# A change to a kernel

A Trainium2 kernel in Tile for eight cores. Each change is traced through the code before it is run; then its result is given, and at the end why.

## The inputs

From the reference program:

~~~python
kernel_name = 'mk_prb_d1_jaxref_r8_989fe9'
_drawn_inputs = setup_float32
def setup_float32(seed: int=0):
    np.random.seed(seed)
    _w = jnp.asarray
    def _L0_attn_setup():
        import jax, jax.numpy as jnp
        import numpy as np
        H = 16
        TOPK_RATIO = 0.05
        LN_EPS = 1e-05
        def _layernorm(t, gamma, beta):
            mu = t.mean(-1, keepdims=True)
            var = t.var(-1, keepdims=True)
            return (t - mu) * jax.lax.rsqrt(var + LN_EPS) * gamma + beta
        key = jax.random.key(0)
        ks = jax.random.split(key, 4)
        B, N, C = (2, 256, 128)
        x = jax.random.normal(ks[0], (B, N, C), dtype=jnp.float32)
        Wqkv = jax.random.normal(ks[1], (3 * C, C), dtype=jnp.float32) * (1.0 / np.sqrt(C))
        Wproj = jax.random.normal(ks[2], (C, C), dtype=jnp.float32) * (1.0 / np.sqrt(C))
        return {'x': x, 'Wqkv': Wqkv, 'bqkv': jnp.zeros((3 * C,), jnp.float32), 'q_gamma': jnp.ones((C // H,), jnp.float32), 'q_beta': jnp.zeros((C // H,), jnp.float32), 'k_gamma': jnp.ones((C // H,), jnp.float32), 'k_beta': jnp.zeros((C // H,), jnp.float32), 'alpha': jnp.full((H,), 0.5, jnp.float32), 'Wproj': Wproj, 'bproj': jnp.zeros((C,), jnp.float32)}
    _L0_attn_in = _L0_attn_setup()
    def _L0_ffn_setup():
        import jax, jax.numpy as jnp
        import numpy as np
        NUM_OPS, B, T, D = (8, 8, 64, 128)
        key = jax.random.key(0)
        k1, k2, k3, k4 = jax.random.split(key, 4)
        x = jax.random.normal(k1, (B, T, D), dtype=jnp.float32)
        W = jax.random.normal(k2, (NUM_OPS, D, D), dtype=jnp.float32) * 0.02
        b = jnp.zeros((NUM_OPS, D), dtype=jnp.float32)
        logits = 0.001 * jax.random.normal(k3, (NUM_OPS,), dtype=jnp.float32)
        u = jax.random.uniform(k4, (NUM_OPS,), dtype=jnp.float32, minval=1e-06, maxval=1.0 - 1e-06)
        return {'x': x, 'W': W, 'b': b, 'logits': logits, 'u': u}
    _L0_ffn_in = _L0_ffn_setup()
    _d = {'L0_attn_x': _L0_attn_in['x'], 'L0_attn_Wqkv': _L0_attn_in['Wqkv'], 'L0_attn_bqkv': _L0_attn_in['bqkv'], 'L0_attn_q_gamma': _L0_attn_in['q_gamma'], 'L0_attn_q_beta': _L0_attn_in['q_beta'], 'L0_attn_k_gamma': _L0_attn_in['k_gamma'], 'L0_attn_k_beta': _L0_attn_in['k_beta'], 'L0_attn_alpha': _L0_attn_in['alpha'], 'L0_attn_Wproj': _L0_attn_in['Wproj'], 'L0_attn_bproj': _L0_attn_in['bproj'], 'L0_ffn_W': _L0_ffn_in['W'], 'L0_ffn_b': _L0_ffn_in['b'], 'L0_ffn_logits': _L0_ffn_in['logits'], 'L0_ffn_u': _L0_ffn_in['u']}
    _x0 = _d['L0_attn_x']
    _d['L0_attn_x'] = jax.random.normal(jax.random.fold_in(jax.random.key(0), 1), (32, 256, 128), dtype=_x0.dtype)
    del _x0
    return _d
def setup_float32(seed=0):
    import zlib
    import numpy as np
    out = dict(_drawn_inputs(seed))
    spreads = {'L0_attn_bqkv': (0.0, 0.1),
     'L0_attn_q_gamma': (1.0, 0.2),
     'L0_attn_q_beta': (0.0, 0.1),
     'L0_attn_k_gamma': (1.0, 0.2),
     'L0_attn_k_beta': (0.0, 0.8),
     'L0_attn_alpha': (0.5, 0.6),
     'L0_attn_bproj': (0.0, 0.1),
     'L0_ffn_b': (0.0, 0.1)}
    factors = {}
    for name, (base, spread) in spreads.items():
        noise = np.random.default_rng([zlib.crc32(name.encode()), seed]).standard_normal(out[name].shape)
        drawn = base * np.exp(spread * noise) if base else spread * noise
        out[name] = jnp.asarray(drawn.astype(out[name].dtype))
    for name, factor in factors.items():
        out[name] = (out[name] * factor).astype(out[name].dtype)
    return out
def setup_inputs():
    return {k: jnp.asarray(v).astype(jnp.bfloat16) for k, v in setup_float32(0).items()}
~~~

## The kernel

This version passes the check below.

~~~python
import itertools
import numpy as np
import ml_dtypes
import concourse.bass as bass
from concourse import mybir
F32, F16, BF16, F32R = mybir.dt.float32, mybir.dt.float16, mybir.dt.bfloat16, mybir.dt.float32r
ALU = mybir.AluOpType
AF = mybir.ActivationFunctionType
AX = mybir.AxisListType
NB = 4
SCALE = 1.0 / float(np.sqrt(8.0))
EPS = 1e-5
def input_shard_spec():
    return {"L0_attn_x": (("core_a", "core_b", "hbm"), None, None)}
def kernel(tc, ins, outs):
    nc = tc.nc
    V, A, G, T, S = nc.vector, nc.scalar, nc.gpsimd, nc.tensor, nc.sync
    x, out = ins["L0_attn_x"], outs[0]
    blk = (np.arange(128)[:, None] // 8 == np.arange(128)[None, :] // 8).astype(np.float32)
    eye = np.eye(128, dtype=np.float32)
    sel = np.zeros((128, 4, 128), np.float32)
    for g in range(4):
        for j in range(4):
            for d in range(8):
                sel[32 * g + 8 * j + d, j, 32 * g + d] = 1.0
    selq = sel.copy()
    for g in range(4):
        selq[:, :, 32 * g + 16:32 * g + 24] = sel[:, :, 32 * g:32 * g + 8]
    one_rows = np.zeros((128, 1), np.float32)
    for g in range(4):
        one_rows[32 * g + 8:32 * g + 11] = 1.0
    c16 = nc.inline_tensor(np.concatenate([eye, eye - blk / 8, blk], 1).astype(np.float16), name="c16")
    cs16 = nc.inline_tensor(np.stack([sel, selq], 1).reshape(128, 1024).astype(np.float16), name="cs16")
    c32 = nc.inline_tensor(np.concatenate([one_rows, np.tile(np.arange(8, dtype=np.float32), (128, 1))], 1), name="c32")
    pad = np.zeros((128, 3, 4, 32), np.float32)
    for j in range(4):
        for a, val in enumerate((1.0, 2e-8, 1e-8)):
            pad[:, a, j, 8 * j:8 * j + 8] = val
    cbf = nc.inline_tensor(pad.reshape(128, 384).astype(ml_dtypes.bfloat16), name="cbf")
    with (
        tc.sbuf_pool(name="const", bufs=1) as cp,
        tc.sbuf_pool(name="batch", bufs=2) as bp,
        tc.sbuf_pool(name="work", bufs=4) as wp,
        tc.psum_pool(name="ps", bufs=1) as pp,
    ):
        xts = [cp.tile([128, 2, 128], BF16, name=f"xt{b}") for b in range(NB)]
        S.dma_start(out=xts[0][:], in_=x[0].rearrange("(p t) c -> p t c", t=2))
        wq = cp.tile([128, 3, 128], BF16, name="wq")
        A.dma_start(out=wq[:], in_=ins["L0_attn_Wqkv"].rearrange("(s o) c -> o s c", s=3))
        k16 = cp.tile([128, 3, 128], F16, name="k16")
        S.dma_start(out=k16[:], in_=c16[:, :].rearrange("p (a b) -> p a b", a=3))
        ident, cmat, bmask = k16[:, 0, :], k16[:, 1, :], k16[:, 2, :]
        A.preload_act_table_set("natural_log_exp_and_others")
        rw = cp.tile([1, 640], BF16, name="rw")
        off, o = {}, 0
        for nm in ("L0_attn_bqkv", "L0_attn_q_gamma", "L0_attn_k_gamma", "L0_attn_q_beta", "L0_attn_k_beta",
                   "L0_attn_alpha", "L0_attn_bproj", "L0_ffn_logits", "L0_ffn_u"):
            n = ins[nm].shape[0]
            off[nm] = (o, n)
            o += n
        def row(nm, lo=0, n=None):
            a, m = off[nm]
            return rw[0:1, a + lo:a + lo + (m if n is None else n)]
        def load_row(eng, nm):
            eng.dma_start(out=row(nm), in_=ins[nm][:].unsqueeze(0))
        load_row(S, "L0_attn_bqkv")
        bavg = cp.tile([128, 128], F32R, name="bavg")
        kc32 = cp.tile([128, 9], F32, name="kc32")
        for nm in ("L0_attn_k_gamma", "L0_attn_k_beta", "L0_attn_q_gamma", "L0_attn_q_beta"):
            load_row(S, nm)
        S.dma_start(out=kc32[:], in_=c32[:, :])
        onerow, iota = kc32[:, 0:1], kc32[:, 1:9]
        ksel = cp.tile([128, 2, 4, 128], F16, name="ksel")
        S.dma_start(out=ksel[:], in_=cs16[:, :].rearrange("p (a j c) -> p a j c", a=2, j=4))
        S.dma_start(out=xts[1][:], in_=x[1].rearrange("(p t) c -> p t c", t=2))
        wp_ = cp.tile([128, 128], BF16, name="wp_")
        S.dma_start(out=wp_[:], in_=ins["L0_attn_Wproj"][:, :])
        load_row(S, "L0_attn_alpha")
        onesp = cp.tile([128, 3, 4, 32], BF16, name="onesp")
        S.dma_start(out=onesp[:], in_=cbf[:, :].rearrange("p (a j c) -> p a j c", a=3, j=4))
        for nm in ("L0_ffn_logits", "L0_ffn_u", "L0_attn_bproj"):
            load_row(S, nm)
        wb = cp.tile([128, 8, 128], BF16, name="wb")
        S.dma_start(out=wb[:], in_=ins["L0_ffn_W"].rearrange("n d e -> d n e"))
        fb = cp.tile([8, 128], BF16, name="fb")
        S.dma_start(out=fb[:], in_=ins["L0_ffn_b"][:, :])
        for b in range(2, NB):
            S.dma_start(out=xts[b][:], in_=x[b].rearrange("(p t) c -> p t c", t=2))
        epst = cp.tile([128, 1], F32, name="epst")
        V.memset(epst[:], EPS)
        onec = cp.tile([128, 1], F32, name="onec")
        V.memset(onec[:], 1.0)
        ones = cp.tile([1, 256], BF16, name="ones")
        V.memset(ones[:], 1.0)
        KP = [cp.tile([128, 4, 256], F16, name=f"KP{b}") for b in range(NB)]
        QP = [cp.tile([128, 4, 256], F16, name=f"QP{b}") for b in range(NB)]
        QTM = [cp.tile([128, 2, 4, 4, 32], F16, name=f"QTM{b}") for b in range(2)]
        VP = [cp.tile([128, 2, 16, 32], BF16, name=f"VP{b}") for b in range(2)]
        VS = [cp.tile([128, 2, 132], BF16, name=f"VS{b}") for b in range(2)]
        KE = [[cp.tile([128, 4, 256], F16, name=f"KE{b}{g}") for g in range(4)] for b in range(2)]
        KT = [[cp.tile([128, 4, 256], F16, name=f"KT{b}{g}") for g in range(4)] for b in range(2)]
        KD = [[cp.tile([128, 4, 128], F16, name=f"KD{b}{g}") for g in range(4)] for b in range(2)]
        KN = [cp.tile([128, 4, 128], F16, name=f"KN{b}") for b in range(2)]
        B8 = [cp.tile([128, 2, 4, 9], F32, name=f"B8{b}") for b in range(3)]
        for t_ in B8:
            V.memset(t_[:], 3.0e38)
        idr = cp.tile([128, 2, 128], F32R, name="idr")
        def zero(t_):
            G.memset(t_[:].rearrange("p j n -> p (j n)").bitcast(F32), 0.0)
        for b in range(2):
            for ts_ in (KE, KD, KT):
                for t_ in ts_[b]:
                    zero(t_)
            G.memset(QTM[b][:], 0.0)
            G.memset(VP[b][:], 0.0)
            G.memset(VS[b][:], 1.0)
        wqk = cp.tile([128, 256], F16, name="wqk")
        bqk = cp.tile([128, 2], BF16, name="bqk")
        bqc = cp.tile([128, 2], F32, name="bqc")
        bqr = cp.tile([1, 256], F16, name="bqr")
        wv = cp.tile([128, 128], BF16, name="wv")
        gb = cp.tile([128, 4], F32, name="gb")
        pw = pp.tile([128, 512], F32, name="pw", tag="st", bufs=3)
        pc = pp.tile([128, 16], F32, name="pc", tag="st", bufs=3)
        pb = pp.tile([1, 256], F32, name="pb", tag="sc", bufs=3)
        def first_consts():
            T.matmul(pw[:, 0:128], lhsT=wq[:, 0, :], rhs=cmat, start=True, stop=True)
            T.matmul(pw[:, 128:256], lhsT=wq[:, 1, :], rhs=cmat, start=True, stop=True)
            T.matmul(pw[:, 256:384], lhsT=wq[:, 2, :], rhs=ident, start=True, stop=True)
            for i in range(2):
                T.matmul(pc[:, i:i + 1], lhsT=row("L0_attn_bqkv", 128 * i, 128), rhs=ones[0:1, 0:1], start=True, stop=True)
            A.copy(out=wqk[:], in_=pw[:, 0:256])
            A.copy(out=bqk[:], in_=pc[:, 0:2])
            A.activation(bavg[:], bmask, AF.Copy, scale=0.125)
        def more_consts():
            T.matmul(pc[:, 8:10], lhsT=cmat, rhs=bqk[:], start=True, stop=True)
            A.copy(out=bqc[:], in_=pc[:, 8:10])
            rx = cp.tile([1, 4, 16, 8], BF16, name="rx")
            V.tensor_copy(rx[:], row("L0_attn_q_gamma", 0, 32).rearrange("p (i d) -> p i d", i=4).unsqueeze(2).to_broadcast([1, 4, 16, 8]))
            for i in range(4):
                T.matmul(pc[:, 2 + i:3 + i], lhsT=rx[0:1, i].rearrange("p a d -> p (a d)"), rhs=ones[0:1, 0:1], start=True, stop=True)
            V.tensor_copy(gb[:], pc[:, 2:6])
        def more_consts2():
            for i, c in enumerate((1.0, -1.0)):
                A.activation(idr[:, i, :], ident, AF.Copy, scale=c)
            A.copy(out=wv[:], in_=pw[:, 256:384])
            for i in range(2):
                T.matmul(pb[:, 128 * i:128 * i + 128], lhsT=bqk[:, i:i + 1], rhs=cmat, start=True, stop=True)
            A.copy(out=bqr[:], in_=pb[:])
        late = {}
        def late_consts():
            pw2 = pp.tile([128, 512], F32, name="ms", tag="ms", bufs=1)
            T.matmul(pw2[:, 0:128], lhsT=wp_[:], rhs=ident, start=True, stop=True)
            wpt = cp.tile([128, 128], BF16, name="wpt")
            A.copy(out=wpt[:], in_=pw2[:, 0:128])
            al = cp.tile([128, 6], F32, name="al")
            ax = cp.tile([1, 16, 8], BF16, name="ax")
            G.tensor_copy(ax[:], row("L0_attn_alpha").unsqueeze(2).to_broadcast([1, 16, 8]))
            yield
            pa = pp.tile([128, 32], F32, name="pa", tag="ms", bufs=1)
            T.matmul(pa[:, 0:1], lhsT=ax[:].rearrange("p a d -> p (a d)"), rhs=ones[0:1, 0:1], start=True, stop=True)
            T.matmul(pa[:, 8:16], lhsT=ones[:, 0:128], rhs=row("L0_ffn_logits"), start=True, stop=True)
            T.matmul(pa[:, 16:24], lhsT=ones[:, 0:128], rhs=row("L0_ffn_u"), start=True, stop=True)
            lu = cp.tile([128, 2, 8], F32, name="lu")
            A.copy(out=lu[:].rearrange("p a b -> p (a b)"), in_=pa[:, 8:24])
            alb = cp.tile([128, 1], F32, name="alb")
            A.copy(out=alb[:], in_=pa[:, 0:1])
            yield
            A.activation(al[:, 0:1], alb[:], AF.Abs)
            A.activation(al[:, 2:3], alb[:], AF.Sign)
            A.activation(al[:, 1:2], al[:, 0:1], AF.Exp, scale=-1.0)
            lnu = cp.tile([128, 8], F32, name="lnu")
            A.activation(lnu[:], lu[:, 1, :], AF.Ln)
            lm = cp.tile([128, 8], F32, name="lm")
            V.max(out=lm[:], in_=lu[:, 0, :])
            yield
            G.tensor_scalar(al[:, 1:2], al[:, 1:2], 1.0, 0.0, op0=ALU.mult, op1=ALU.add)
            A.activation(al[:, 3:4], al[:, 1:2], AF.Ln, bias=onec[:])
            A.activation(al[:, 3:4], al[:, 3:4], AF.Exp, scale=-1.0)
            el = cp.tile([128, 8], F32, name="el")
            A.activation(el[:], lu[:, 0, :], AF.Exp, bias=lm[:, 0:1], scale=-1.0)
            yield
            G.tensor_scalar(al[:, 3:4], al[:, 3:4], -0.5, al[:, 2:3], op0=ALU.add, op1=ALU.mult)
            G.tensor_scalar(al[:, 4:5], al[:, 3:4], 1.0, 0.5, op0=ALU.mult, op1=ALU.add)
            G.tensor_scalar(al[:, 5:6], al[:, 3:4], -1.0, 0.5, op0=ALU.mult, op1=ALU.add)
            late.update(wpt=wpt, a=al[:, 4:5], na=al[:, 5:6])
            sc = cp.tile([128, 8], F32, name="sc")
            G.tensor_tensor(sc[:], el[:], lnu[:], op=ALU.mult)
            yield
            yield
            sm = cp.tile([128, 8], F32, name="sm")
            V.max(out=sm[:], in_=sc[:])
            si = cp.tile([128, 8], mybir.dt.uint32, name="si")
            V.max_index(out=si[:], in_max=sm[:], in_values=sc[:])
            yield
            sif = cp.tile([128, 1], F32, name="sif")
            V.tensor_copy(sif[:], si[:, 0:1])
            yield
            oh = cp.tile([128, 8], F32, name="oh")
            V.tensor_scalar(oh[:], iota, sif[:], None, op0=ALU.is_equal)
            oh16 = cp.tile([128, 8], F16, name="oh16")
            V.tensor_scalar(oh16[:], iota, sif[:], None, op0=ALU.is_equal)
            yield
            po = pp.tile([8, 128], F16, name="po", tag="ms", bufs=1)
            T.transpose(po[:], oh16[:], ident)
            ohT = cp.tile([8, 128], BF16, name="ohT")
            A.copy(out=ohT[:], in_=po[:])
            wsel = cp.tile([128, 128], F32, name="wsel")
            wtmp = cp.tile([128, 128], F32, name="wtmp")
            G.tensor_scalar(wsel[:], wb[:, 0, :], oh[:, 0:1], 1.0, op0=ALU.mult, op1=ALU.mult)
            for i in range(1, 8):
                yield
                G.tensor_scalar(wtmp[:], wb[:, i, :], oh[:, i:i + 1], 1.0, op0=ALU.mult, op1=ALU.mult)
                G.tensor_tensor(wsel[:], wsel[:], wtmp[:], op=ALU.add)
            wf = cp.tile([128, 128], BF16, name="wf")
            G.tensor_copy(wf[:], wsel[:])
            late.update(wf=wf, ohT=ohT)
        st = {}
        every = [cp.tile([128, 8, 256], BF16, name=f"every{b}") for b in range(NB)]
        def prologue(b):
            s = st[b] = {}
            xt = xts[b]
            E0 = b == 0
            bs = bp.tile([128, 2, 6], F32, name="bs")
            mv = bp.tile([128, 2, 2], F32, name="mv")
            for t in range(2):
                V.bn_stats(out=bs[:, t, :], in_=xt[:, t, :])
            for t in range(2):
                V.bn_aggr(out=mv[:, t, :], in_=bs[:, t, :])
            yield
            rs = bp.tile([128, 2], F32, name="rs")
            A.activation(rs[:], mv[:, :, 1], AF.Ln, bias=epst[:])
            A.activation(rs[:], rs[:], AF.Exp, scale=-0.5)
            yield
            nm = bp.tile([128, 2], F32, name="nm")
            V.scalar_tensor_tensor(nm[:], mv[:, :, 0], -1.0, rs[:], op0=ALU.mult, op1=ALU.mult)
            xn = bp.tile([128, 2, 128], F16, name="xn")
            for t in range(2):
                (V if E0 else G).tensor_scalar(xn[:, t, :], xt[:, t, :], rs[:, t:t + 1], nm[:, t:t + 1], op0=ALU.mult, op1=ALU.add)
            yield
            pt = pp.tile([128, 2, 128], F16, name="pt", tag="ms", bufs=1)
            xnT = s["xnT"] = bp.tile([128, 256], F16, name="xnT", bufs=4)
            for t in range(2):
                T.transpose(pt[:, t, :], xn[:, t, :], ident)
            A.copy(out=xnT[:], in_=pt[:])
            yield
            pq = pp.tile([128, 2, 256], F32, name="pq", tag="ms", bufs=1)
            sq = bp.tile([128, 2, 256], F32R, name="sq", bufs=1)
            rq = bp.tile([128, 2, 256], F32, name="rq", bufs=1)
            qn = bp.tile([128, 2, 256], F32, name="qn", bufs=1)
            qk = bp.tile([128, 2, 256], F16, name="qk")
            def affine(eng, i):
                eng.tensor_scalar(qk[:, i, :], qn[:, i, :], gb[:, i:i + 1], gb[:, 2 + i:3 + i], op0=ALU.mult, op1=ALU.add)
            if E0:
                for i in (1, 0):
                    T.matmul(pq[:, i, :], lhsT=wqk[:, 128 * i:128 * i + 128], rhs=xnT[:], start=True, stop=True)
                for i in (1, 0):
                    A.activation(sq[:, i, :], pq[:, i, :], AF.Square, bias=bqc[:, i:i + 1])
                yield
                pv = pp.tile([128, 2, 256], F32, name="pv", tag="st", bufs=3)
                for i in (1, 0):
                    T.matmul(pv[:, i, :], lhsT=bavg[:], rhs=sq[:, i, :], start=True, stop=True)
                for i in (1, 0):
                    A.activation(rq[:, i, :], pv[:, i, :], AF.Ln, bias=epst[:])
                    A.activation(rq[:, i, :], rq[:, i, :], AF.Exp, scale=-0.5)
                yield
                for i in (1, 0):
                    V.scalar_tensor_tensor(qn[:, i, :], pq[:, i, :], bqc[:, i:i + 1], rq[:, i, :], op0=ALU.add, op1=ALU.mult)
                    affine(V, i)
                yield
            else:
                qc = bp.tile([128, 2, 256], F32, name="qc", bufs=1)
                for i in (1, 0):
                    T.matmul(pq[:, i, :], lhsT=wqk[:, 128 * i:128 * i + 128], rhs=xnT[:], start=True, stop=False)
                    T.matmul(pq[:, i, :], lhsT=bqr[:, 128 * i:128 * i + 128], rhs=ones[:], start=False, stop=True)
                A.activation(sq[:], pq[:], AF.Square)
                A.copy(out=qc[:], in_=pq[:])
                yield
                pv = pp.tile([128, 2, 256], F32, name="pv", tag="ms", bufs=1)
                for i in (1, 0):
                    T.matmul(pv[:, i, :], lhsT=bavg[:], rhs=sq[:, i, :], start=True, stop=True)
                A.activation(rq[:], pv[:], AF.Ln, bias=epst[:])
                A.activation(rq[:], rq[:], AF.Exp, scale=-0.5)
                yield
                for i in (1, 0):
                    G.tensor_tensor(qn[:, i, :], qc[:, i, :], rq[:, i, :], op=ALU.mult)
                    affine(G, i)
                yield
            def pad_out(i, j0, n, eng=A):
                pz = pp.tile([128, 2, 256], F32, name="pz", tag="ms", bufs=1)
                for k in range(n):
                    T.matmul(pz[:, k, :], lhsT=ksel[:, 1 - i, j0 + k, :], rhs=qk[:, i, :], start=True, stop=True)
                dst = (KP if i else QP)[b][:, j0:j0 + n, :]
                if i:
                    A.activation(dst, pz[:, 0:n, :], AF.Identity, bias=onerow)
                elif eng is V:
                    V.tensor_copy(dst, pz[:, 0:n, :])
                else:
                    A.copy(out=dst, in_=pz[:, 0:n, :])
            def negate(eng, j0, n):
                eng.tensor_scalar(KN[b % 2][:, j0:j0 + n, :], KP[b][:, j0:j0 + n, 0:128], -1.0, 1.0, op0=ALU.mult, op1=ALU.mult)
            def spread(first):
                if first:
                    for g in range(4):
                        lo = 32 * g
                        S.dma_start(out=KD[b % 2][g][lo:lo + 8], in_=KP[b][lo:lo + 8, :, 128:256])
                        S.dma_start(out=KD[b % 2][g][lo + 16:lo + 24], in_=KN[b % 2][lo:lo + 8])
                for g in range(4):
                    lo = 32 * g
                    rows = 9 if first else 11
                    S.dma_start(out=(KE if first else KT)[b % 2][g][lo:lo + rows], in_=KP[b][lo:lo + rows])
            if E0:
                pad_out(1, 0, 1)
                pad_out(0, 0, 1, V)
                negate(V, 0, 1)
                yield
                pad_out(1, 1, 1)
                pad_out(0, 1, 1, V)
                negate(G, 1, 1)
                yield
                pad_out(1, 2, 2)
                negate(G, 2, 2)
                spread(True)
                yield
                pad_out(0, 2, 2)
                spread(False)
            else:
                pad_out(1, 0, 2)
                negate(G, 0, 2)
                yield
                pad_out(1, 2, 2)
                negate(G, 2, 2)
                spread(True)
                yield
                spread(False)
                pad_out(0, 0, 2)
                yield
                pad_out(0, 2, 2)
            yield
            ptk = pp.tile([128, 2, 2, 128], F16, name="ptk", tag="ms", bufs=1)
            for t in range(2):
                for i in range(2):
                    T.transpose(ptk[:, t, i, :], qk[:, i, 128 * t:128 * t + 128], ident)
            tks = bp.tile([128, 2, 2, 128], F16, name="tks")
            A.copy(out=tks[:], in_=ptk[:])
            yield
            qtm = QTM[b % 2]
            for t in range(2):
                G.tensor_copy(qtm[:, t, :, :, 0:8].rearrange("p j g d -> p g j d"),
                              tks[:, t, 0, :].rearrange("p (g j d) -> p g j d", g=4, j=4))
            mx = bp.tile([128, 64], F16, name="mx")
            tk = tks[:].rearrange("p t i (h d) -> p (t i h) d", d=8)
            V.tensor_reduce(mx[:], tk, axis=AX.X, op=ALU.max)
            ls = bp.tile([128, 64, 8], F16, name="ls", bufs=1)
            V.tensor_tensor(ls[:], tk, mx[:].unsqueeze(2).to_broadcast([128, 64, 8]), op=ALU.subtract)
            pvv = pp.tile([128, 2, 128], F32, name="pvv", tag="ms", bufs=1)
            for t in range(2):
                T.matmul(pvv[:, t, :], lhsT=xnT[:, 128 * t:128 * t + 128], rhs=wv[:], start=True, stop=False)
                T.matmul(pvv[:, t, :], lhsT=ones[:, 0:128], rhs=row("L0_attn_bqkv", 256, 128), start=False, stop=True)
            vs, vp = VS[b % 2], VP[b % 2]
            A.copy(out=vs[:, :, 0:128], in_=pvv[:])
            yield
            ex = bp.tile([128, 2, 2, 128], F16, name="ex")
            A.activation(ex[:], ls[:].rearrange("p (t i h) d -> p t i (h d)", t=2, i=2), AF.Exp)
            yield
            for t in range(2):
                a = vp[:, t]
                dst = bass.AP(a.tensor, a.offset, [list(a.ap[0]), [128, 4], [40, 4], [1, 8]])
                G.tensor_copy(dst, vs[:, t, 0:128].rearrange("p (g j d) -> p g j d", g=4, j=4))
            sk = bp.tile([128, 2, 16], F32, name="sk")
            V.tensor_reduce(sk[:], ex[:, :, 1, :].rearrange("p t (h d) -> p t h d", d=8), axis=AX.X, op=ALU.add)
            pe = pp.tile([128, 2, 128], F16, name="pe", tag="ms", bufs=1)
            for t in range(2):
                T.transpose(pe[:, t, :], ex[:, t, 0, :], ident)
            eqT = bp.tile([128, 256], F16, name="eqT")
            A.copy(out=eqT[:], in_=pe[:])
            yield
            A.activation(sk[:], sk[:], AF.Ln)
            A.activation(sk[:], sk[:], AF.Exp, scale=-1.0)
            yield
            kf = bp.tile([128, 2, 16, 8], F16, name="kf")
            for t in range(2):
                G.tensor_tensor(kf[:, t], ex[:, t, 1, :].rearrange("p (h d) -> p h d", d=8),
                                sk[:, t, :].unsqueeze(2).to_broadcast([128, 16, 8]), op=ALU.mult)
            yield
            pkv = pp.tile([128, 132], F32, name="pkv", tag="ms", bufs=1)
            for t in range(2):
                T.matmul(pkv[:, 0:129], lhsT=kf[:, t].rearrange("p h d -> p (h d)"), rhs=vs[:, t, 0:129], start=(t == 0), stop=(t == 1))
            kvs = bp.tile([128, 132], F32, name="kvs")
            A.copy(out=kvs[:, 0:129], in_=pkv[:, 0:129])
            yield
            kvb = bp.tile([128, 128], BF16, name="kvb")
            ks = bp.tile([128, 1], F32, name="ks")
            ksb = bp.tile([128, 128], F16, name="ksb")
            G.tensor_scalar(ks[:], kvs[:, 128:129], 1.0, 1e-6, op0=ALU.mult, op1=ALU.add)
            G.tensor_tensor(kvb[:], kvs[:, 0:128], bmask, op=ALU.mult)
            G.tensor_scalar(ksb[:], bmask, ks[:], 1.0, op0=ALU.mult, op1=ALU.mult)
            yield
            pl = pp.tile([128, 2, 256], F32, name="pl", tag="ms", bufs=1)
            T.matmul(pl[:, 0, :], lhsT=kvb[:], rhs=eqT[:], start=True, stop=True)
            T.matmul(pl[:, 1, :], lhsT=ksb[:], rhs=eqT[:], start=True, stop=True)
            rl = bp.tile([128, 256], F32, name="rl", bufs=1)
            A.activation(rl[:], pl[:, 1, :], AF.Ln)
            A.activation(rl[:], rl[:], AF.Exp, scale=-1.0)
            pls = bp.tile([128, 256], F32, name="pls", bufs=1)
            A.activation(pls[:], pl[:, 0, :], AF.Copy, scale=late["na"])
            yield
            ol = s["ol"] = bp.tile([128, 256], F32, name="ol", bufs=3)
            G.tensor_tensor(ol[:], pls[:], rl[:], op=ALU.mult)
        U = {}
        NU = 4 * NB
        NH = 4 * NU
        def diff(n, cnt=2):
            if n < 8 and cnt == 2:
                diff(n, 1)
                diff(n + 1, 1)
                return
            pd = pp.tile([128, 2, 2, 128], F32, name="dd", tag="st", bufs=3)
            for k in range(cnt):
                u, g = divmod(n + k, 4)
                b, j = divmod(u, 4)
                lo = 32 * g
                for t in range(2):
                    q = QP[b][:, j, 128 * t:128 * t + 128]
                    if cnt == 1:
                        T.matmul(pd[:, k, t, :], lhsT=q[lo:lo + 8], rhs=KP[b][lo:lo + 8, j, 128:256], start=True, stop=False, skip_group_check=True)
                        T.matmul(pd[:, k, t, :], lhsT=q[lo:lo + 8], rhs=KN[b][lo:lo + 8, j, :], start=False, stop=True, skip_group_check=True)
                    else:
                        T.matmul(pd[:, k, t, :], lhsT=q, rhs=KD[b % 2][g][:, j, :], start=True, stop=True, skip_group_check=True)
            r = wp.tile([128, cnt, 2, 128], F32R, name=f"r{cnt}", bufs=4)
            A.activation(r[:], pd[:, 0:cnt], AF.Relu)
            for k in range(cnt):
                U["r", n + k] = r[:, k]
        def scores(n):
            u, g = divmod(n, 4)
            b, j = divmod(u, 4)
            lo = 32 * g
            if g == 0:
                U[u] = dict(m8=wp.tile([128, 2, 4, 16], F32, name="m8"), es={})
            ps = U[u]["ps", g] = pp.tile([128, 2, 256], F32, name="sc", tag="sc", bufs=3)
            for t in range(2):
                q = QP[b][:, j, 128 * t:128 * t + 128]
                if u < 2:
                    T.matmul(ps[:, t, :], lhsT=q[lo:lo + 8], rhs=KP[b][lo:lo + 8, j, :], start=(t == 0), stop=(n < 2), skip_group_check=True)
                else:
                    T.matmul(ps[:, t, :], lhsT=q, rhs=KE[b % 2][g][:, j, :], start=(t == 0), stop=False, skip_group_check=True)
            r = U.pop(("r", n), None)
            for i in range(2 if r is not None else 0):
                T.matmul(ps[:, :, 128 * i:128 * i + 128], lhsT=idr[:, i, :], rhs=r, start=False, stop=True, skip_group_check=True)
        def topk(n, other=()):
            u, g = divmod(n, 4)
            ps, m8, b8 = U[u].pop(("ps", g)), U[u]["m8"], B8[u % 3]
            other = iter(other)
            full = n < 2
            w = 256 if full else 128
            s2 = wp.tile([128, 2, w], F32, name=f"s2{w}", bufs=2 if full else 4)
            if full:
                V.memset(b8[:, :, g, 1:9], -3.0e38)
            for t in range(2):
                V.max(out=m8[:, t, g, 0:8], in_=ps[:, t, 0:w])
                next(other, None)
            for t in range(2):
                V.match_replace(out=s2[:, t, :], in_to_replace=m8[:, t, g, 0:8], in_values=ps[:, t, 0:w], imm_value=-3.0e38)
                next(other, None)
            for t in range(2 if not full else 0):
                V.max(out=b8[:, t, g, 1:9], in_=ps[:, t, 128:256])
                next(other, None)
            for t in range(2):
                V.max(out=m8[:, t, g, 8:16], in_=s2[:, t, :])
                next(other, None)
            for _ in other:
                pass
        def early(u, g0=0, g1=4):
            b, j = divmod(u, 4)
            v1, q8 = U[u]["m8"][:, :, g0:g1, 0], QTM[b % 2][:, :, j, g0:g1, 8]
            mg = U[u]["mg", g0] = wp.tile([128, 2, g1 - g0], F32, name="mg")
            A.activation(mg[:], v1, AF.Abs, scale=4e-6)
            A.activation(q8, v1, AF.Copy, scale=-1.0)
        def early_v(u, g0=0, g1=4):
            b, j = divmod(u, 4)
            v1, q8 = U[u]["m8"][:, :, g0:g1, 0], QTM[b % 2][:, :, j, g0:g1, 8]
            pm = [wp.tile([128, 2, g1 - g0], F32, name=f"pm{k}") for k in range(2)]
            V.tensor_scalar(q8, v1, -1.0, None, op0=ALU.mult)
            yield
            for k, c in enumerate((4e-6, -4e-6)):
                V.scalar_tensor_tensor(pm[k][:], v1, c, q8, op0=ALU.mult, op1=ALU.subtract)
            yield
            c0 = U[u]["c0", g0] = wp.tile([128, 2, g1 - g0], F32, name="c0")
            V.tensor_tensor(c0[:], pm[0][:], pm[1][:], op=ALU.max)
        def stats(u, g0=0, g1=4):
            b, j = divmod(u, 4)
            n = g1 - g0
            m8, b8, qtm = U[u]["m8"][:], B8[u % 3][:], QTM[b % 2]
            q8, q9, q10 = (qtm[:, :, j, g0:g1, r] for r in (8, 9, 10))
            mn = wp.tile([128, 2, n, 2, 7], F32, name="mn")
            for t in range(2):
                av = bass.AP(m8.tensor, m8.offset + 64 * t + 16 * g0 + 11, [list(m8.ap[0]), [16, n], [1, 2], [-1, 7]])
                bv = bass.AP(b8.tensor, b8.offset + 36 * t + 9 * g0, [list(b8.ap[0]), [9, n], [0, 2], [1, 7]])
                V.tensor_tensor(mn[:, t], av, bv, op=ALU.min)
                yield
            vw = U[u]["vw", g0] = wp.tile([128, 2, n, 2], F32, name="vw")
            V.tensor_reduce(vw[:], mn[:], axis=AX.X, op=ALU.max)
            yield
            sm = U[u]["sm", g0] = wp.tile([128, 2, n], F32, name="sm")
            V.tensor_tensor(sm[:], vw[:, :, :, 0], vw[:, :, :, 1], op=ALU.add)
        def stats2(u, g0=0, g1=4):
            b, j = divmod(u, 4)
            n = g1 - g0
            q8, q9, q10 = (QTM[b % 2][:, :, j, g0:g1, r] for r in (8, 9, 10))
            sm = U[u].pop(("sm", g0))
            if ("c0", g0) in U[u]:
                c0 = U[u].pop(("c0", g0))
            else:
                c0 = wp.tile([128, 2, n], F32, name="c0")
                V.scalar_tensor_tensor(c0[:], q8, -1.0, U[u].pop(("mg", g0))[:], op0=ALU.mult, op1=ALU.add)
                yield
            w = wp.tile([128, 2, n], F32, name="w")
            V.scalar_tensor_tensor(q9, sm[:], -0.5, c0[:], op0=ALU.mult, op1=ALU.add)
            V.scalar_tensor_tensor(w[:], sm[:], -0.5, c0[:], op0=ALU.mult, op1=ALU.add)
            yield
            V.tensor_tensor(q10, w[:], q9, op=ALU.subtract)
        def stats_t(u, g0=0, g1=4):
            b, j = divmod(u, 4)
            qtm = QTM[b % 2]
            lo, hi = 32 * g0, 32 * g1
            pqa = pp.tile([128, 2, 128], F16, name="pqa", tag="st", bufs=3)
            for t in range(2):
                T.transpose(pqa[lo:hi, t, :], qtm[:, t, j, g0:g1].rearrange("p g r -> p (g r)"), ident)
            if g0 == 0:
                U[u]["qa"] = wp.tile([128, 256], F16, name="qa", bufs=3)
            A.copy(out=U[u]["qa"][lo:hi, :], in_=pqa[lo:hi].rearrange("p t n -> p (t n)"))
        def keys(n, rows):
            u, g = divmod(n, 4)
            b, j = divmod(u, 4)
            qa = U[u]["qa"]
            if u == NU - 1:
                return KP[b][32 * g:32 * g + rows, j, :], qa[32 * g:32 * g + rows, :]
            return (KE if rows == 9 else KT)[b % 2][g][:, j, :], qa[:]
        def wexp(n):
            u, g = divmod(n, 4)
            kp, qa = keys(n, 9)
            pE = pp.tile([128, 2, 256], F32, name="st", tag="st", bufs=3)
            for mh in range(2):
                T.matmul(pE[:, mh, :], lhsT=kp[:, 128 * mh:128 * mh + 128], rhs=qa, start=True, stop=True)
            e = wp.tile([128, 2, 256], F16, name="e", bufs=16)
            A.activation(e[:], pE[:], AF.Exp, scale=SCALE)
            U[u]["es"][g] = [e]
        def wsel_(n, on_dve):
            u, g = divmod(n, 4)
            kp, qa = keys(n, 11)
            pT = pp.tile([128, 2, 256], F32, name="st", tag="st", bufs=3)
            for mh in range(2):
                T.matmul(pT[:, mh, :], lhsT=kp[:, 128 * mh:128 * mh + 128], rhs=qa, start=True, stop=True)
            em = wp.tile([128, 2, 256], F16, name="em", bufs=12)
            e = U[u]["es"][g][0]
            if on_dve:
                V.scalar_tensor_tensor(em[:], pT[:], 0.0, e[:], op0=ALU.is_ge, op1=ALU.mult)
            else:
                sg = wp.tile([128, 2, 256], F16, name="sg", bufs=6)
                A.activation(sg[:], pT[:], AF.Sign)
                G.tensor_tensor(em[:], e[:], sg[:], op=ALU.mult)
            U[u]["es"][g] += [em, on_dve]
        def av_mm(u, mh, heads=range(4)):
            b, j = divmod(u, 4)
            if "av" not in st[b]:
                st[b]["av"] = pp.tile([128, 2, 256], F32, name="av", tag="av", bufs=1)
            av, es = st[b]["av"], U[u]["es"]
            both = (("v", 0, 0), ("v", 1, 0), (0, 0, 1), (0, 1, 1), (1, 0, 1))
            kept = (("v", 1, 0), (0, 1, 1), (2, 0, 1))
            for k in range(5):
                for g in heads:
                    plan = kept if es[g][2] else both
                    if k >= len(plan):
                        continue
                    which, src, slot = plan[k]
                    lhsT = VP[b % 2][:, mh, 4 * g + j, :] if which == "v" else onesp[:, which, j, :]
                    last = j == 3 and mh == 1 and (k == len(plan) - 1 or (slot == 0 and plan[k + 1][2] == 1))
                    T.matmul(av[32 * g:32 * g + 32, slot, :], lhsT=lhsT, rhs=es[g][src][:, mh, :],
                             start=(j == 0 and mh == 0 and k == 0), stop=last, skip_group_check=True)
        def epilogue(b, cc):
            s = st[b]
            av = s["av"]
            tail = b == NB - 1
            pf = None
            def proj_pre():
                nonlocal pf
                pf = pp.tile([128, 2, 128], F32, name="pf", tag="sc" if tail else "st", bufs=3)
                for t in range(2):
                    T.matmul(pf[:, t, :], lhsT=s["xnT"][:, 128 * t:128 * t + 128], rhs=late["wf"][:], start=(t == 0), stop=False, skip_group_check=True)
                    T.matmul(pf[:, t, :], lhsT=ident, rhs=xts[b][:, t, :], start=False, stop=False, skip_group_check=True)
                    T.matmul(pf[:, t, :], lhsT=late["ohT"][:], rhs=fb[:], start=False, stop=False, skip_group_check=True)
                    T.matmul(pf[:, t, :], lhsT=ones[:, 0:128], rhs=row("L0_attn_bproj"), start=False, stop=False, skip_group_check=True)
            if tail:
                proj_pre()
                yield
            rd = bp.tile([128, 256], F32, name="rd", bufs=1)
            A.activation(rd[:], av[:, 1, :], AF.Ln)
            A.activation(rd[:], rd[:], AF.Exp, scale=-1.0)
            if not tail:
                an = bp.tile([128, 256], F32, name="an", bufs=1)
                A.activation(an[:], av[:, 0, :], AF.Copy, scale=late["a"])
            yield
            o1 = bp.tile([128, 256], F32, name="o1", bufs=1)
            oT = bp.tile([128, 256], BF16, name="oT")
            if tail:
                V.scalar_tensor_tensor(o1[:], av[:, 0, :], late["a"], rd[:], op0=ALU.mult, op1=ALU.mult)
                V.tensor_tensor(oT[:], o1[:], s["ol"][:], op=ALU.add)
            else:
                G.tensor_tensor(o1[:], an[:], rd[:], op=ALU.mult)
                G.tensor_tensor(oT[:], o1[:], s["ol"][:], op=ALU.add)
            yield
            yield
            if not tail:
                proj_pre()
            for t in range(2):
                T.matmul(pf[:, t, :], lhsT=oT[:, 128 * t:128 * t + 128], rhs=late["wpt"][:], start=False, stop=True, skip_group_check=True)
            fin = bp.tile([128, 2, 128], BF16, name="fin")
            A.copy(out=fin[:], in_=pf[:])
            cc.remote_dma_broadcast_einops(every[b][:], fin[:].rearrange("p t c -> p (t c)"), remote_sem=cc.sems[b], repeat="R p f -> S p R f")
            cc.wait_inc(cc.sems[b], 16, acquire=[every[b][:]])
            S.dma_start(out=out.rearrange("(r b) (p t) c -> b p r (t c)", b=NB, t=2)[b], in_=every[b][:])
        LU = NU - 1
        e_at, t_at, a_at = {}, {}, {}
        for n in range(4 * LU - 12):
            e_at.setdefault(n + 7, []).append(n)
            t_at.setdefault(n + 9, []).append(n)
        for u in range(LU - 3):
            a_at.setdefault(4 * u + 14, []).append((u, 0))
            a_at.setdefault(4 * u + 15, []).append((u, 1))
        for tab, rows in (
            (e_at, ((-8, (48, 49)), (-7, (50, 51)), (-5, (52, 53)), (-4, (54, 55)), (-2, (56, 57, 58)), (-1, (59,)), (0, (60, 61)))),
            (t_at, ((-7, (48,)), (-6, (49, 50)), (-5, (51,)), (-4, (52, 53)), (-3, (54, 55)), (-2, (56,)), (-1, (57, 58)), (0, (59,)))),
            (a_at, ((-3, ((12, 0),)), (-2, ((12, 1),)), (-1, ((13, 0),)), (0, ((13, 1),)))),
        ):
            for k, what in rows:
                tab.setdefault(NH - 1 + k, []).extend(what)
        with (
            tc.manual_schedule(),
            tc.collective(replica_groups=[list(range(8))], shared_outs=[e[:] for e in every], sems=NB) as cc,
        ):
            pro0, pro1 = prologue(0), prologue(1)
            for k in range(10):
                next(pro0)
                if k == 1:
                    first_consts()
                if k == 3:
                    more_consts()
                if k == 6:
                    more_consts2()
                if k == 7:
                    scores(0)
                if k == 8:
                    scores(1)
                    diff(2)
            for k in range(4):
                next(pro1)
            gens = [(pro0, 0, 1), (late_consts(), 0, 1), (pro1, 0, 2)]
            for i in range(NH):
                u, g = divmod(i, 4)
                if i + 2 < NH:
                    scores(i + 2)
                for b in (2, 3):
                    if i == 16 * b - 24 + b % 2:
                        gens.append((prologue(b), i, 2))
                if i % 16 == 12 and i > 16:
                    gens.append((epilogue(i // 16 - 1, cc), i, 1))
                for item in list(gens):
                    gen, i0, step = item
                    if (i - i0) % step == 0 and next(gen, 1) is not None:
                        gens.remove(item)
                if i % 2 and i + 4 < NH:
                    diff(i + 3)
                ch = itertools.chain
                if g == 0 and u == LU:
                    topk(i, ch(early_v(u - 1), stats(u - 1), stats2(u - 1)))
                elif g == 0 and u:
                    topk(i, stats(u - 1))
                elif g == 1 and u and u < LU:
                    topk(i, stats2(u - 1))
                elif u == LU and g == 2:
                    topk(i, ch(early_v(u, 0, 2), stats(u, 0, 2), stats2(u, 0, 2)))
                else:
                    topk(i)
                for n in e_at.get(i, []):
                    wexp(n)
                for n in t_at.get(i, []):
                    wsel_(n, False)
                for a in a_at.get(i, []):
                    av_mm(*a)
                if u == LU:
                    if g == 0:
                        stats_t(u - 1)
                    elif g == 2:
                        stats_t(u, 0, 2)
                elif g == (1 if u == LU - 1 else 2) and u:
                    stats_t(u - 1)
                if g == 3 and u < LU - 1:
                    early(u)
            for gen, _, _ in gens:
                for _ in gen:
                    pass
            n0 = 4 * LU
            for _ in ch(early_v(LU, 2, 4), stats(LU, 2, 4), stats2(LU, 2, 4)):
                pass
            wsel_(n0, True)
            wsel_(n0 + 1, True)
            stats_t(LU, 2, 4)
            for n in (n0 + 2, n0 + 3):
                wexp(n)
                wsel_(n, True)
            av_mm(LU - 1, 0)
            av_mm(LU - 1, 1)
            epi = epilogue(NB - 1, cc)
            next(epi)
            for hs in ((0, 1), (2, 3)):
                for mh in range(2):
                    av_mm(LU, mh, hs)
            for _ in epi:
                pass
~~~

## The check

Each version is built for the chip and then run in the instruction-level simulator with its race detector on. The run must end, and the outputs must be finite and agree with the reference within bounds. A version can fail by a data race, a semaphore race, a deadlock, NaN or inf, wrong values, a read of memory that it has not written, or a refusal by the build. The simulator fills memory that was never written with NaN and refuses most reads of bytes that still belong to an earlier tile. Tile gives a tile its slot at its first write; tiles of one tag take their slots in the order in which the code first writes them, while other ready work may be reordered; a deadlock over slots is found when the kernel is built. The race detector takes semaphore waits and drains, with what follows from them, as order. Queue order serves between TensorE's matmuls and transposes, except in the row-tile case below; on another engine it does not order a compute instruction's write after an earlier compute instruction's read, whatever the distance. It also counts as data races, when nothing orders them, two engines on one PSUM bank and 32-partition quadrant, reads included; two matmuls from different row tiles of one tiling mode into one bank and quadrant; and two Pool instructions in which different Q7 cores both read or both write the same 16 partitions, the cores being counted from each operand's start partition. A wait on an engine's compute instruction covers its earlier compute instructions. Most reads of SBUF or PSUM bytes last written under another tensor's name are refused, padding included.

## Change 1, to the kernel above

~~~diff
--- before.py
+++ after.py
@@ -107,13 +107,16 @@
         idr = cp.tile([128, 2, 128], F32R, name="idr")
         def zero(t_):
             G.memset(t_[:].rearrange("p j n -> p (j n)").bitcast(F32), 0.0)
-        for b in range(2):
-            for ts_ in (KE, KD, KT):
-                for t_ in ts_[b]:
-                    zero(t_)
+        def zero_set(b):
             G.memset(QTM[b][:], 0.0)
             G.memset(VP[b][:], 0.0)
             G.memset(VS[b][:], 1.0)
+            for ts_ in (KD, KE, KT):
+                for t_ in ts_[b]:
+                    zero(t_)
+                yield
+        for _ in zero_set(0):
+            pass
         wqk = cp.tile([128, 256], F16, name="wqk")
         bqk = cp.tile([128, 2], BF16, name="bqk")
         bqc = cp.tile([128, 2], F32, name="bqc")
@@ -286,8 +289,8 @@
                     G.tensor_tensor(qn[:, i, :], qc[:, i, :], rq[:, i, :], op=ALU.mult)
                     affine(G, i)
                 yield
-            def pad_out(i, j0, n, eng=A):
-                pz = pp.tile([128, 2, 256], F32, name="pz", tag="ms", bufs=1)
+            def pad_out(i, j0, n, eng=A, tag="ms"):
+                pz = pp.tile([128, 2, 256], F32, name="pz", tag=tag, bufs=1 if tag == "ms" else 3)
                 for k in range(n):
                     T.matmul(pz[:, k, :], lhsT=ksel[:, 1 - i, j0 + k, :], rhs=qk[:, i, :], start=True, stop=True)
                 dst = (KP if i else QP)[b][:, j0:j0 + n, :]
@@ -311,11 +314,11 @@
                     S.dma_start(out=(KE if first else KT)[b % 2][g][lo:lo + rows], in_=KP[b][lo:lo + rows])
             if E0:
                 pad_out(1, 0, 1)
-                pad_out(0, 0, 1, V)
-                negate(V, 0, 1)
-                yield
-                pad_out(1, 1, 1)
-                pad_out(0, 1, 1, V)
+                pad_out(0, 0, 1, V, "st")
+                negate(G, 0, 1)
+                yield
+                pad_out(1, 1, 1, A, "st")
+                pad_out(0, 1, 1)
                 negate(G, 1, 1)
                 yield
                 pad_out(1, 2, 2)
@@ -352,7 +355,8 @@
             tk = tks[:].rearrange("p t i (h d) -> p (t i h) d", d=8)
             V.tensor_reduce(mx[:], tk, axis=AX.X, op=ALU.max)
             ls = bp.tile([128, 64, 8], F16, name="ls", bufs=1)
-            V.tensor_tensor(ls[:], tk, mx[:].unsqueeze(2).to_broadcast([128, 64, 8]), op=ALU.subtract)
+            yield
+            G.tensor_tensor(ls[:], tk, mx[:].unsqueeze(2).to_broadcast([128, 64, 8]), op=ALU.subtract)
             pvv = pp.tile([128, 2, 128], F32, name="pvv", tag="ms", bufs=1)
             for t in range(2):
                 T.matmul(pvv[:, t, :], lhsT=xnT[:, 128 * t:128 * t + 128], rhs=wv[:], start=True, stop=False)
@@ -493,7 +497,12 @@
             m8, b8, qtm = U[u]["m8"][:], B8[u % 3][:], QTM[b % 2]
             q8, q9, q10 = (qtm[:, :, j, g0:g1, r] for r in (8, 9, 10))
             mn = wp.tile([128, 2, n, 2, 7], F32, name="mn")
-            for t in range(2):
+            if n == 4:
+                av = bass.AP(m8.tensor, m8.offset + 11, [list(m8.ap[0]), [16, 8], [1, 2], [-1, 7]])
+                bv = bass.AP(b8.tensor, b8.offset, [list(b8.ap[0]), [9, 8], [0, 2], [1, 7]])
+                V.tensor_tensor(mn[:].rearrange("p t g c i -> p (t g) c i"), av, bv, op=ALU.min)
+                yield
+            for t in range(2 if n < 4 else 0):
                 av = bass.AP(m8.tensor, m8.offset + 64 * t + 16 * g0 + 11, [list(m8.ap[0]), [16, n], [1, 2], [-1, 7]])
                 bv = bass.AP(b8.tensor, b8.offset + 36 * t + 9 * g0, [list(b8.ap[0]), [9, n], [0, 2], [1, 7]])
                 V.tensor_tensor(mn[:, t], av, bv, op=ALU.min)
@@ -621,40 +630,40 @@
             S.dma_start(out=out.rearrange("(r b) (p t) c -> b p r (t c)", b=NB, t=2)[b], in_=every[b][:])
         LU = NU - 1
         e_at, t_at, a_at = {}, {}, {}
-        for n in range(4 * LU - 12):
-            e_at.setdefault(n + 7, []).append(n)
-            t_at.setdefault(n + 9, []).append(n)
+        for n in range(4 * LU - 8):
+            e_at.setdefault(n + (7 if n < 48 else 6), []).append(n)
+            t_at.setdefault(n + (9 if n < 48 else 7), []).append(n)
         for u in range(LU - 3):
             a_at.setdefault(4 * u + 14, []).append((u, 0))
             a_at.setdefault(4 * u + 15, []).append((u, 1))
         for tab, rows in (
-            (e_at, ((-8, (48, 49)), (-7, (50, 51)), (-5, (52, 53)), (-4, (54, 55)), (-2, (56, 57, 58)), (-1, (59,)), (0, (60, 61)))),
-            (t_at, ((-7, (48,)), (-6, (49, 50)), (-5, (51,)), (-4, (52, 53)), (-3, (54, 55)), (-2, (56,)), (-1, (57, 58)), (0, (59,)))),
-            (a_at, ((-3, ((12, 0),)), (-2, ((12, 1),)), (-1, ((13, 0),)), (0, ((13, 1),)))),
+            (e_at, ((58, (52, 53)), (59, (54, 55)), (61, (56, 57)), (62, (58, 59)), (63, (60, 61)))),
+            (t_at, ((59, (52, 53)), (60, (54, 55)), (61, (56,)), (62, (57,)), (63, (58,)))),
+            (a_at, ((60, ((12, 0), (12, 1))), (62, ((13, 0),)), (63, ((13, 1),)))),
         ):
             for k, what in rows:
-                tab.setdefault(NH - 1 + k, []).extend(what)
+                tab.setdefault(k, []).extend(what)
         with (
             tc.manual_schedule(),
             tc.collective(replica_groups=[list(range(8))], shared_outs=[e[:] for e in every], sems=NB) as cc,
         ):
             pro0, pro1 = prologue(0), prologue(1)
-            for k in range(10):
+            for k in range(9):
                 next(pro0)
                 if k == 1:
                     first_consts()
                 if k == 3:
                     more_consts()
+                    next(pro1)
                 if k == 6:
                     more_consts2()
+                    next(pro1)
                 if k == 7:
                     scores(0)
                 if k == 8:
                     scores(1)
                     diff(2)
-            for k in range(4):
-                next(pro1)
-            gens = [(pro0, 0, 1), (late_consts(), 0, 1), (pro1, 0, 2)]
+            gens = [(pro0, 0, 1), (pro1, 0, 1), (zero_set(1), 0, 1)]
             for i in range(NH):
                 u, g = divmod(i, 4)
                 if i + 2 < NH:
@@ -664,6 +673,14 @@
                         gens.append((prologue(b), i, 2))
                 if i % 16 == 12 and i > 16:
                     gens.append((epilogue(i // 16 - 1, cc), i, 1))
+                if i == 2:
+                    gens[0] = (pro0, 2, 2)
+                if i == 5:
+                    gens[1] = (pro1, 4, 2)
+                if i == 4:
+                    gens.append((late_consts(), i, 1))
+                if i == 41:
+                    gens = [(gen, i, 1) for gen, _, _ in gens]
                 for item in list(gens):
                     gen, i0, step = item
                     if (i - i0) % step == 0 and next(gen, 1) is not None:
@@ -692,26 +709,28 @@
                         stats_t(u - 1)
                     elif g == 2:
                         stats_t(u, 0, 2)
-                elif g == (1 if u == LU - 1 else 2) and u:
+                elif g == (1 if u > 12 else 2) and u:
                     stats_t(u - 1)
                 if g == 3 and u < LU - 1:
                     early(u)
+                if i == 62:
+                    epi = epilogue(NB - 1, cc)
+                    next(epi)
             for gen, _, _ in gens:
                 for _ in gen:
                     pass
             n0 = 4 * LU
             for _ in ch(early_v(LU, 2, 4), stats(LU, 2, 4), stats2(LU, 2, 4)):
                 pass
-            wsel_(n0, True)
-            wsel_(n0 + 1, True)
+            for n in (n0 - 1, n0, n0 + 1):
+                wsel_(n, True)
             stats_t(LU, 2, 4)
             for n in (n0 + 2, n0 + 3):
                 wexp(n)
+            for n in (n0 + 2, n0 + 3):
                 wsel_(n, True)
             av_mm(LU - 1, 0)
             av_mm(LU - 1, 1)
-            epi = epilogue(NB - 1, cc)
-            next(epi)
             for hs in ((0, 1), (2, 3)):
                 for mh in range(2):
                     av_mm(LU, mh, hs)
~~~

### Trace

1. Hunks in order, no judgement.
 - `zero_set(b)`: memsets of QTM, VP, VS, then KD, KE, KT, one `yield` per group; set 0 before the schedule, set 1 as a generator.
 - `pad_out(..., tag="ms")`: PSUM tag selectable, "ms" (1 slot) or "st" (3).
 - Batch 0 pads: two of them go to "st", and the first `negate` moves from V to G.
 - `ls`: a new `yield`, and the subtract moves from V to G.
 - `stats`: one `min` over 8 (t, g) pairs when n == 4.
 - `e_at`, `t_at`, `a_at`: new late slots.
 - Pre-loop: 9 steps of pro0, pro1 started at k = 3 and 6; `gens` rates change at i = 2, 4, 5 and 41.
 - `stats_t` is earlier for u = 13; the last epilogue starts at i = 62; the tail is reordered.

2. Is `zero_set(1)` ahead of every real write of set 1? Its steps at i = 0, 1, 2 clear QTM/VP/VS/KD, then KE, then KT; at i = 3 it ends and is removed. pro1 gets segments 1 and 2 before the loop, then 3 to 7 at i = 0 to 4. At i = 5 the entry becomes `(pro1, 4, 2)`, so segment 8 falls at i = 6, 9 at i = 8 (`spread(True)`) and 10 at i = 10 (`spread(False)`). The memsets come first in the code, and Tile orders each partial DMA write after them. VS[1] and VP[1] are filled at i = 18 and 22. KN is not zeroed, but `negate` fills all four j before `spread(True)` reads it.

3. Do `gens[0]` and `gens[1]` still name the right generators? The list is [pro0, pro1, zero]; at i = 3 only the third goes, and late is appended at i = 4. At i = 2 and i = 5 the indices hold. Yes.

4. Does pro0 still lead its readers? Nine steps reach the pads of j = 0 and 1. `scores(0)` at k = 7 and `diff(2)` at k = 8 need j = 0 of QP, KP and KN, all written in segment 8. At i = 0 segment 10 pads keys j = 2, 3 and spreads KD and KE; at i = 1 segment 11 pads the queries and spreads KT. `diff(4)` at i = 1 reads j = 1, `diff(8)` at i = 5 reads KD, and `scores(8)` at i = 6 reads KE. Then segment 12 is at i = 2, 13 at i = 4 (columns 0:8 of QTM), 14 at i = 6, 16 at i = 10 (VP), 21 at i = 20 and 22 at i = 22. `stats_t(0)` at i = 6 and `av_mm(0, 0)` at i = 14 come later. `early(0)` at i = 3 writes column 8, apart from the copy into 0:8. `late["na"]`, needed at i = 20, is set in the fifth late step, i = 8.

5. Can a PSUM slot wait on a later release? On "st", pw, pc and pv take the three slots. Their last reads are `wv` (k = 6), `gb` (k = 3) and the Ln in segment 6 (k = 5). The "st" pads come at k = 7 and k = 8, so every release precedes them. Each pz is 2 x 256 fp32, 2 KiB, one bank; 3 + 3 + 1 + 1 banks stay 8. On "ms", the only tile living over a yield is batch 0's pq, segments 5 to 7, k = 4 to 6; pro1's segments there use no PSUM, and its first "ms" tile is at i = 1. All other "ms" tiles are read within their segment.

6. Are the moved operands legal? `negate` on G reads KP and writes KN, both SBUF. The `ls` subtract reads tks and mx, both SBUF, which respects the Trainium skill's PSUM page rule that GpSimd cannot touch PSUM. All start at partition 0, so no core meets another's 16 partitions. mx and tks have two slots, and the batches holding them are far apart: i = 2 to 6, 14 to 18, 30 to 34, 44 to 46. `ls` has one slot, first written after the yield, at i = 6, 18, 34 and 46; its Exp reader is one segment later.

7. Does the merged `min` address the same elements? m8 is [2, 4, 16], so t steps 64 = 4 x 16 and `[16, 8]` merges; the largest index is 112 + 11 + 1 = 124 of 128. b8 is [2, 4, 9], t steps 36 = 4 x 9, and `[9, 8]` reaches 63 + 6 = 69 of 72. Output (t g), 2, 7 has three free dims like the inputs. For n = 2 the old loop runs. The values are unchanged.

8. What of the speed change at i = 41? pro2 is at segment 17 at i = 40, so 18 to 22 run at 41 to 45. pro3 does segment 8 at i = 39, 9 at 41, 10 at 42, 13 at 45, 14 at 46, 16 at 48, 22 at 54. Old batch 1 readers: `wexp(31)` at 38, before KE[1] at 41; `wsel_(31)` at 40, before KT[1] at 42; `stats_t(7)` at 34; `av_mm(7, 1)` at 43, before VP[1] at 48. For `ol`, the fourth tile at i = 54 takes a slot freed at i = 29. `scores(48)` at i = 46 finds QP[3] from 42.

9. The late tables. For n = 48..51: wexp at 54..57, wsel_ at 55..58. `stats_t(12)` is at u = 13, g = 1, i = 53, after `stats2(12)` in the same trip's `topk`. `stats_t(13)` is at i = 57, before `wexp(52)` at 58. `stats_t(14)` is at 60, before `wexp(56)` at 61. wexp(58, 59) at 62 and wexp(60, 61) at 63 follow `stats_t(15, 0, 2)` at 62. wsel_ covers 52..58 in the loop, and 59..63 in the tail. Nothing is missing or repeated. `av_mm(12)` at 60 follows `wsel_(51)` at 58, and `av_mm(13)` follows `wsel_(55)` at 60.

10. Slots there. Live e at its peak is 44..55 = 12 of 16 at i = 59; em has 44..53 = 10 of 12. qa(12) at 53 reuses qa(9); qa(15) at 62 reuses qa(12), last read by `wsel_(51)` at 58. The av tag has one slot: at i = 60 `epilogue(2)` reads av in its first segment, run before `a_at`, so `av_mm(12, 0)` opens the next av afterwards.

11. Does the early `epi` find its state? `av = s["av"]` runs at i = 62, and `st[3]["av"]` was created at i = 60. Its pf takes an "sc" slot when only ps(63) is live, ps(62) having just been read by `topk(62)`; no later `scores` asks for one. It yields before touching av, so the Ln follows every `av_mm(15)`. xnT, wf and ohT were written long before.

12. Head (g = 3, j = 2) now uses `kept` while its neighbours use `both`. Do scales mix? `both` doubles numerator and denominator, with 2e-8 against 1e-8, and each (g, j) owns its own 8 rows. The ratio is the same. The start flag is given only at j = 0, mh = 0, k = 0, per quadrant; u = 14 has no `last`.

13. Weighing: no fault was met. The riskiest new access is the `spread` DMA into KD[1] and KE[1] after in-loop memsets, closed by `gens[1] = (pro1, 4, 2)`, which puts it at i = 8, behind the memsets of i = 0 and 1. The version is expected to pass; the residue is in builder scheduling not printed here.

Verdict before the run: it passes the check (chance of passing: 87 in 100).

### Result

The version passed the check.

## Why change 1 passed

A near version read memory that it had not written, or went out of bounds:

~~~text
concourse.bass_interp.WorkerFailure: Worker process crashed during simulation: 1 (exit code 1), 2 (exit code 1), 3 (exit code 1), 4 (exit code 1), 5 (exit code 1), 6 (exit code 1), 7 (exit code 1), 8 (exit code 1)
Worker 1 raised RuntimeError: Attempt to read data for sbuf tensor QP1_153 (id: 28) accessed memory that's uninitialized
(The other workers' errors are in this exception's `raised`, and on stderr.)
~~~

From that version to this one:

~~~diff
--- before.py
+++ after.py
@@ -664,5 +664,5 @@
                     scores(1)
                     diff(2)
-            gens = [(pro0, 0, 1), (zero_set(1), 0, 1), (pro1, 0, 2)]
+            gens = [(pro0, 0, 1), (pro1, 0, 1), (zero_set(1), 0, 1)]
             for i in range(NH):
                 u, g = divmod(i, 4)
@@ -676,4 +676,6 @@
                 if i == 2:
                     gens[0] = (pro0, 2, 2)
+                if i == 5:
+                    gens[1] = (pro1, 4, 2)
                 if i == 4:
                     gens.append((late_consts(), i, 1))
~~~

The deadline that decides is the first read of QP[1]. `if i % 2 and i + 4 < NH: diff(i + 3)` issues `diff(16)` at i = 13. It takes `q = QP[b][:, j, ...]` with b = 1, j = 0. `scores(16)` follows at i = 14, ahead of the generators' turn. QP[1] for j = 0, 1 is written by `pad_out(0, 0, 2)` in prologue segment 10.

Here pro1 runs two segments before the loop. `(pro1, 0, 1)` runs segments 3 to 7 at i = 0 to 4. `gens[1] = (pro1, 4, 2)` then gives segment 8 at i = 6, 9 at 8 and 10 at 10, three trips before `diff(16)`. The passing kernel reached the same trip differently: four segments before the loop, then every second trip.

The near version kept `(pro1, 0, 2)` with only two segments done beforehand. Segment 3 fell at i = 0 and segment 10 at i = 14, so both reads were issued before the write. A read that precedes every write in the code has no write to depend on, so Tile adds no wait. The message names `QP1_153` as uninitialized but not the reader; likely it is `diff(16)`. The deciding rule comes from the code's issue order together with that message. The initial rate in the list saves the deadline. The faster start without the later slowdown was not run.

On a chip. No chip run of this version is shown, and a pass in the simulator leaves that open.

The trace in hindsight. Step 2 decided it: its count, segment 10 at i = 10, is right, but for segment 10 it names only `spread(False)` and never sets `pad_out(0, 0, 2)` against `diff(16)` at i = 13 and `scores(16)` at i = 14. The deadline the near version missed therefore went unchecked.

False, step 9: "wexp(58, 59) at 62 and wexp(60, 61) at 63 follow `stats_t(15, 0, 2)` at 62". In trip 62 the `e_at` loop runs before `stats_t`, so 58 and 59 precede it. They belong to u = 14 and need `stats_t(14)`, at i = 60.

False, step 13: "closed by `gens[1] = (pro1, 4, 2)`". Without that line `spread(True)` would come at i = 6, still behind the memsets.

False in a detail, step 1: no rate changes at i = 4; `late_consts()` joins the list there.

The pass settles the scheduling doubt left in step 13.

To carry over. When a generator's starting steps or rate change in a kernel like this, list the trip of each segment that writes a buffer and compare it with the earliest look-ahead reader, here `diff(i + 3)` and `scores(i + 2)`, including their place within the trip.
